# A change to a kernel

A Trainium2 kernel in raw Bass. Each change is traced through the code before it is run; then its result is given, and at the end why.

## The inputs

From the reference program:

~~~python
kernel_name = 'mk_xattn_ffn_d2_seqx_r8_d4d31c'
~~~

The reference program's inputs, by name, type and shape:

~~~text
x: float32 [16, 128, 128]
ctx_1024: float32 [16, 128, 128]
L0_xattn_Wq: float32 [128, 8]
L0_xattn_bq: float32 [8]
L0_xattn_Wout: float32 [128, 128]
L0_xattn_bout: float32 [128]
L0_ffn_fc1_A: float32 [32, 128, 64]
L0_ffn_fc1_B: float32 [32, 64, 512]
L0_ffn_fc2_A: float32 [32, 512, 64]
L0_ffn_fc2_B: float32 [32, 64, 128]
L0_ffn_fc1_logits: float32 [32]
L0_ffn_fc2_logits: float32 [32]
L1_xattn_Wq: float32 [128, 128]
L1_xattn_bq: float32 [128]
L1_xattn_Wk: float32 [128, 128]
L1_xattn_bk: float32 [128]
L1_xattn_Wv: float32 [128, 128]
L1_xattn_bv: float32 [128]
L1_xattn_Wo: float32 [128, 128]
L1_xattn_bo: float32 [128]
L1_ffn_w_r1: float32 [128, 32]
L1_ffn_b_r1: float32 [32]
L1_ffn_w_r2: float32 [32, 8]
L1_ffn_b_r2: float32 [8]
L1_ffn_w_h1: float32 [128, 32]
L1_ffn_b_h1: float32 [32]
L1_ffn_w_h2: float32 [32, 1]
L1_ffn_b_h2: float32 [1]
L1_ffn_expert_w1: float32 [8, 256, 64]
L1_ffn_expert_b1: float32 [8, 64]
L1_ffn_expert_w2: float32 [8, 64, 384]
L1_ffn_expert_b2: float32 [8, 384]
L1_ffn_w_s1: float32 [256, 64]
L1_ffn_b_s1: float32 [64]
L1_ffn_w_s2: float32 [64, 384]
L1_ffn_b_s2: float32 [384]
L1_ffn_shared_weight: float32 []
L1_ffn_w_f1: float32 [128, 256]
L1_ffn_b_f1: float32 [256]
L1_ffn_w_f2: float32 [256, 128]
L1_ffn_b_f2: float32 [128]
L1_ffn_integration_weight: float32 [128]
L1_ffn_mu: float32 [128]
~~~

## The kernel

This version passes the check below. Parts that the changes do not touch are left out, as marked.

~~~python
import numpy as np
import concourse.bass as bass
from concourse import mybir
from contextlib import ExitStack
B, S, D = 16, 128, 128
T = B * S
CH = 512
NCH = T // CH
BPC = CH // S
DH, HEADS = 8, 16
NF = S // 2 + 1
TOPK = int(2 * np.log(256))
PRIM, RANK, FF = 32, 64, 512
KC = PRIM * RANK // 128
FT = FF // 128
E, H, HT = 8, 64, 4
ITER = 2
EPS = 1e-5
NEG = -3.0e38
ORDER = (0, 7, 1, 2, 3, 4, 5, 6)
TILES = ((0, None), (1, 0), (1, 1), (2, 0), (2, 1), (3, 0), (3, 1))
NT = len(TILES)
PACK_A = [("wv", 128, D), ("wq8", 128, DH), ("bq8", 128, DH), ("log1", 128, PRIM), ("log2", 128, PRIM),
# ... lines 24 to 26 left out
VK = D + DH
VB = CH // VK
VG = -(-B // VB)
PACK_B = [("ew1", 128, 2 * E * H), ("ws1", 128, 4 * H), ("wq", 128, D),
# ... lines 31 to 36 left out
PACK_C = [("ew2", 128, HT * 3 * D), ("ws2", 128, 3 * D), ("eb2", 128, 3 * D)]
def columns(layout):
    at, out = 0, {}
    for name, rows, cols in layout:
        out[name] = (rows, at, cols)
        at += cols
    return out, at
def build(nc, d_xtok, d_xT, d_ctxT, d_packA, d_packB, d_packC, d_a1, d_b1, d_a2, d_b2, d_out):
    F, BF, U32 = mybir.dt.float32, mybir.dt.bfloat16, mybir.dt.uint32
    FR = mybir.dt.float32r
    ALU, ACT, AX = mybir.AluOpType, mybir.ActivationFunctionType, mybir.AxisListType
# ... lines 48 to 50 left out
    SCALE = 1.0 / float(np.sqrt(np.float32(D)))
    ctx = ExitStack()
    with ctx:
        def sb(name, shape, dt=F):
            return ctx.enter_context(nc.sbuf_tensor(name, shape, dt))
        sems = {}
        def sem(name):
            if name not in sems:
                sems[name] = ctx.enter_context(nc.semaphore(name))
            return sems[name]
        xtok_at = (nc.sbuf_base + 31) // 32 * 32
        xtok_f = sb("xtok", [128, B * D])
        xtok = xtok_f[:, :].rearrange("p (b d) -> p b d", b=B)
        xT = sb("xT", [128, T])
        ctxT_at = (nc.sbuf_base + 31) // 32 * 32
        ctxT = sb("ctxT", [128, T])
# ... lines 67 to 75 left out
        PIECE = KC * 128
        ring_at = nc.sbuf_base
        ring = sb("ring", [128, 5 * PIECE])
        def b1_piece(i):
            return ring[:, i * PIECE:(i + 1) * PIECE].rearrange("p (k n) -> p k n", n=FF)
        def a2_piece(f):
            at = (f + 4) % 5
            return ring[:, at * PIECE:(at + 1) * PIECE].rearrange("p (k n) -> p k n", k=KC)
        KP = PIECE // FF
        def A(name, a=0, b=None):
            r, at, n = colA[name]
            return pA[0:r, at + a:at + (n if b is None else b)]
        def W(name, a=0, b=None):
            r, at, n = colB[name]
            return pB[0:r, at + a:at + (n if b is None else b)]
        ps = ctx.enter_context(nc.psum_tensor("ps", [128, 8 * CH], F))
# ... lines 92 to 143 left out
        pT = att[:, 4].rearrange("p a (b k) -> p a b k", b=BPC)
        xi = sb("xi", [128, T])
        r1 = ctxT[0:33, 0:2 * CH].rearrange("p (a n) -> p a n", a=2)
        lg = sb("lg", [128, B, E])
# ... lines 148 to 176 left out
        def C(name):
            r, at, n = colC[name]
            return packC[0:r, at:at + n]
# ... lines 180 to 187 left out
        def placed(name, cols, at):
            return nc.alloc_sbuf_tensor_at(name, [128, cols], FR, offset=at)[:, :]
# ... lines 190 to 207 left out
        rr = ctxT[:, 3 * CH:4 * CH]
        res = xT
        def ck(c):
            return slice(c * CH, (c + 1) * CH)
        ident = A("ident")
        block = ctx.enter_context(nc.Block())
        def hid_bank(s, j):
            return bank[(1, 0, 5, 0, 5)[j] if s == 0 else (6, 7)[j % 2]]
        def vk_bank(g):
            return bank[2 + g % 2][:, 0:VB * VK].rearrange("p (b n) -> p b n", b=VB)
        STEPS = ITER * NCH
        ALPHA, BETA, GATE = 0, 1, 2
        def parts(s):
            return (BETA, GATE) if s < NCH else (BETA, ALPHA, GATE)
        def group(s, i):
            return 2 * s + i if s < NCH else 2 * NCH + 3 * (s - NCH) + i
        def group_of(s, part):
            return group(s, parts(s).index(part))
        def owner(n):
            s = next(r for r in range(STEPS) if n < group(r, len(parts(r))))
            return s, parts(s)[n - group(s, 0)]
        LAST = group(STEPS - 1, 2)
        def group_ps(n):
            return ps[:, (n % 2) * 3 * CH:(n % 2 + 1) * 3 * CH].rearrange("p (k n) -> p k n", k=3)
        HC = CH // 2
        def cut(i):
            return slice(i * HC, (i + 1) * HC)
        def refined(engine, n):
            engine.wait_ge(sem("xi") if n <= NCH else sem("res"), n if n <= NCH else n - NCH)
        def masked(s):
            return hm_odd if s % 2 else hm_even
        SLOTS = NCH + 2
        LN = {("ffn", 0): 0, ("ffn", 1): 1}
        for t in range(SLOTS):
            for which, c in (("att", t - 1), ("ffn", t + 2), ("rt", t - 2)):
                if 0 <= c < NCH:
                    LN[which, c] = len(LN)
        @block.sync
        def _(sp):
            for dst, src, name in ((pA[:, :], d_packA, "in_A"),
                                   (ctxT[:, 0:T // 2], d_ctxT[:, 0:T // 2], "in_ctx_0"),
                                   (ctxT[:, T // 2:T], d_ctxT[:, T // 2:T], "in_ctx_1"),
                                   (xtok[:, :, :], d_xtok, "in_xtok"), (xT[:, :], d_xT, "in_x"),
                                   (a1[:, :, :], d_a1, "in_a1")):
                sp.dma_start(dst, src).then_inc(sem(name), 16)
            for i in range(4):
                sp.dma_start(b1_piece(i), d_b1[:, i * KP:(i + 1) * KP, :]).then_inc(sem(f"in_b1_{i}"), 16)
            sp.dma_start(b2[:, :, :], d_b2).then_inc(sem("in_b2"), 16)
            for f in range(FT):
                if f:
                    sp.wait_ge(sem("w1_piece"), f)
                sp.dma_start(a2_piece(f), d_a2[:, :, f * 128:(f + 1) * 128]).then_inc(sem(f"in_a2_{f}"), 16)
            sp.dma_start(pB[:, :], d_packB).then_inc(sem("in_B"), 16)
            sp.dma_start(packC, d_packC).then_inc(sem("in_C"), 16)
            for c in range(NCH - 1):
                sp.wait_ge(sem("res"), c + 1)
                sp.dma_start(d_out[:, ck(c)], res[:, ck(c)]).then_inc(sem("out"), 16)
            for i in range(2):
                part = slice((NCH - 1) * CH + i * HC, (NCH - 1) * CH + (i + 1) * HC)
                sp.wait_ge(sem("res"), NCH + i)
                sp.dma_start(d_out[:, part], res[:, part]).then_inc(sem("out"), 16)
            sp.wait_ge(sem("out"), 16 * (NCH + 1))
        @block.gpsimd
        def _(pool):
            pool.memset(mhalf[:, :], -0.5).then_inc(sem("mhalf"), 1)
            pool.memset(ones[:, :], 1.0).then_inc(sem("ones"), 1)
            pool.wait_ge(sem("mhalf"), 1)
            pool.wait_ge(sem("veps"), 1)
            pool.tensor_tensor(rstd[:, :], veps[:, :], mhalf[:, :], ALU.pow).then_inc(sem("rstd"), 1)
            pool.wait_ge(sem("rstd"), 1)
            pool.wait_ge(sem("v_ps"), VG)
            pool.wait_ge(sem("k_ps"), NCH)
            pool.memset(r1[32:33, :, :], 1.0).then_inc(sem("r1one"), 1)
            pool.wait_ge(sem("r1one"), 1)
            for n in range(3 * NCH):
                pool.wait_ge(sem("lve"), n + 1)
                pool.tensor_tensor(lrs[:, n % 2, :], lve[:, n % 2, :], mhalf[:, 0:BPC], ALU.pow)\
                    .then_inc(sem("lrs"), 1)
        @block.scalar
        def _(act):
            act.wait_ge(sem("lgn"), 2)
            for i, n in enumerate(("log1", "log2")):
                act.activation(lg_e[:, i, :], A(n), ACT.Exp, bias=lg_n[:, i:i + 1],
                               accum_out=lg_n[:, 2 + i:3 + i]).then_inc(sem("lge"), 1)
            act.wait_ge(sem("cw_ps"), 1)
            act.activation(cw[:, :, :], bank[1][0:NF, 0:2 * D].rearrange("p (a d) -> p a d", a=2),
                           ACT.Copy).then_inc(sem("cw"), 1)
            act.wait_ge(sem("wvo_ps"), 1)
            act.activation(A("wv"), bank[6][:, 0:D], ACT.Copy).then_inc(sem("wvo"), 1)
            for g in range(VG):
                b0, nb = g * VB, min(VB, B - g * VB)
                act.wait_ge(sem("v_ps"), g + 1)
                act.wait_ge(sem("k8"), g + 1)
                act.activation(vtok[:, b0:b0 + nb, :], vk_bank(g)[:, 0:nb, 0:D], ACT.Copy)\
                    .then_inc(sem("v"), 1)
            for c in range(NCH):
                act.wait_ge(sem("k_ps"), c + 1)
                act.activation(kT[:, ck(c)], bank[6 + c % 2][:, :], ACT.Identity, bias=A("bk"))\
                    .then_inc(sem("k"), 1)
            act.wait_ge(sem("negmax"), 1)
            act.activation(ecor[:, 0, :], cor[:, 0, :], ACT.Exp, bias=red[:, 6:7]).then_inc(sem("ecor"), 1)
            act.wait_ge(sem("w1_ps"), 1)
            act.activation(w1[:, :], bank[6][:, :], ACT.Copy).then_inc(sem("w1"), 1)
            act.wait_ge(sem("y_ps"), 1)
            act.activation(yb[:, :], bank[4][:, 0:128], ACT.Identity, bias=A("bout")).then_inc(sem("yb"), 1)
            def ln_evac(which, c, dst):
                act.wait_ge(sem("zt_ps"), LN[which, c] + 1)
                act.activation(dst, bank[6][:, :], ACT.Copy).then_inc(sem("z"), 1)
            def z_ffn(c):
                if c >= 2:
                    act.wait_ge(sem("fh_ps"), FT * (c - 1))
                ln_evac("ffn", c, zT[:, c % 2, :])
            def z_att(c):
                if c >= 1:
                    act.wait_ge(sem("q_ps"), c)
                ln_evac("att", c, z3[:, :])
            def gelus(c, tiles):
                for f in tiles:
                    act.wait_ge(sem("fh_ps"), FT * c + f + 1)
                    if c >= 2:
                        act.wait_ge(sem("fo_ps"), c - 1)
                    act.activation(hB[:, c % 2, f, :], bank[2 + f % 2][:, :], ACT.Gelu_apprx_tanh)\
                        .then_inc(sem("fh"), 1)
            def q_evac(c):
                act.wait_ge(sem("q_ps"), c + 1)
                if c == 0:
                    act.wait_ge(sem("bqs"), 1)
                if c >= 2:
                    act.wait_ge(sem("s_ps"), c - 1)
                act.activation(qT[:, c % 2, :], bank[5][:, :], ACT.Identity, bias=bqs[:, 0:1], scale=SCALE)\
                    .then_inc(sem("q"), 1)
            def exps(c):
                act.wait_ge(sem("nmax"), c + 1)
                if c >= 2:
                    act.wait_ge(sem("pn"), c - 1)
                for j in range(BPC):
                    act.activation(prob[:, c % 2, j, :], bank[7][:, j * S:(j + 1) * S], ACT.Exp,
                                   bias=nmax[:, c % 2, j:j + 1], accum_out=psum_[:, c % 2, j:j + 1])\
                        .then_inc(sem("prob"), 1)
            def r1_gelu(c):
                act.wait_ge(sem("r1_ps"), c + 1)
                if c >= 2:
                    act.wait_ge(sem("lg_ps"), c - 1)
                act.activation(r1[0:32, c % 2, :], bank[4][0:32, :], ACT.Gelu, bias=W("br1"))\
                    .then_inc(sem("r1"), 1)
            def second_exp(c, n=1):
                act.wait_ge(sem("dl"), c + n)
                t = slice(c * BPC, (c + n) * BPC)
                act.activation(rt[:, 6, t], rt[:, 4, t], ACT.Exp).then_inc(sem("de"), 1)
            def expand_evac(c, ba, bb):
                for k in range(2):
                    act.wait_ge(sem("idx_ps"), 2 * c + k + 1)
                    act.activation(idx[:, c, k, :], bank[(ba, bb)[k]][:, :], ACT.Copy)\
                        .then_inc(sem("idx"), 1)
            def weights_evac(c, ba, bb):
                for k in range(2):
                    act.wait_ge(sem("c_ps"), 2 * c + k + 1)
                    act.activation(cb[:, c, k, :], bank[(ba, bb)[k]][:, :], ACT.Copy).then_inc(sem("cb"), 1)
# ... lines 366 to 399 left out
            for t in range(SLOTS):
# ... lines 401 to 434 left out
                if q:
                    ln_evac("rt", t - 2, xi[:, ck(t - 2)])
                if q:
                    r1_gelu(t - 2)
# ... lines 439 to 442 left out
            def state_high(s):
                c = s % NCH
                act.wait_ge(sem("hid_ps"), 5 * s)
                if s >= NCH:
                    act.wait_ge(sem("xi"), c + 1)
                act.activation(x_hi, xi[:, ck(c)], ACT.Copy).then_inc(sem("xhi"), 1)
                if s >= NCH:
                    act.wait_ge(sem("v1"), c + 1)
                    act.activation(v_hi, vT[:, ck(c)], ACT.Copy).then_inc(sem("vhi"), 1)
            def refine1(s):
                for j in range(2):
                    act.wait_ge(sem("f1_ps"), 2 * s + j + 1)
                    if s >= 1:
                        act.wait_ge(sem("f2_ps"), s)
                    act.activation(fh[:, j, :], bank[7 - j], ACT.Gelu, bias=W("bf1", j, j + 1))\
                        .then_inc(sem("fhg"), 1)
            def halt1(s):
                act.wait_ge(sem("h1_ps"), s + 1)
                if s >= 1:
                    act.wait_ge(sem("h2_ps"), s)
                    refined(act, s)
                act.activation(h1, bank[7], ACT.Gelu, bias=W("bh1")).then_inc(sem("h1f"), 1)
                act.activation(h1s, bank[7], ACT.Gelu, bias=W("bh1")).then_inc(sem("h1"), 1)
            def refine2(s):
                act.wait_ge(sem("f2_ps"), s + 1)
                if s >= 1:
                    refined(act, s)
                act.activation(rr, bank[7], ACT.Identity, bias=bfi[:, 0:1], scale=iwh[:, 0:1])\
                    .then_inc(sem("rr"), 1)
                act.wait_ge(sem("h2_ps"), s + 1)
                act.activation(th, bank[6], ACT.Tanh, bias=bh2h[:, 0:1], scale=0.5)\
                    .then_inc(sem("th"), 1)
            def squashed(s, part):
                n = group_of(s, part)
                if s >= 1:
                    act.wait_ge(sem("xn"), s)
                if part == BETA:
                    if s >= NCH:
                        act.wait_ge(sem("xi"), s % NCH + 1)
                    else:
                        act.wait_ge(sem("z"), LN["rt", s] + 1)
                    act.activation(ne, xi[:, ck(s % NCH)], ACT.Identity, bias=W("mu"), scale=-1.0)\
                        .then_inc(sem("ne"), 1)
                act.wait_ge(sem("part_ps"), n + 1)
                out = (al, bg[:, 0], bg[:, 1])[part]
                f, scale, bias = (ACT.Softplus, 1.0, W("bs2", BETA, BETA + 1)) if part == BETA else \
                    (ACT.Tanh, 0.5, bs2h[:, part:part + 1])
                act.activation(out[:, 0], group_ps(n)[:, 0], f, scale=scale, bias=bias).then_inc(sem("squash"), 1)
                act.activation(out[:, 1:3], group_ps(n)[:, 1:3], f, scale=scale).then_inc(sem("squash"), 1)
            def last_gate():
                n = group_of(STEPS - 1, GATE)
                for k in range(2):
                    act.wait_ge(sem("stream_ps"), k + 1)
                    act.activation(bg[:, 1, k], group_ps(n)[:, k, :], ACT.Tanh, scale=0.5,
                                   bias=0.0 if k else bs2h[:, GATE:GATE + 1]).then_inc(sem("stream"), 1)
                act.wait_ge(sem("stream_ps"), 3)
                for i in range(2):
                    act.activation(bg[:, 1, 2, cut(i)], group_ps(n)[:, 2, cut(i)], ACT.Tanh, scale=0.5)\
                        .then_inc(sem("stream"), 1)
            def last_hidden(i):
                act.wait_ge(sem("lf_ps"), 3 * i + 1)
                if i == 0:
                    act.wait_ge(sem("h2_ps"), STEPS - 1)
                act.activation(h1[0:32, cut(i)], bank[3 * i][0:32, 0:HC], ACT.Gelu, bias=W("bh1")[0:32])\
                    .then_inc(sem("lfh"), 1)
                for j in range(2):
                    act.wait_ge(sem("lf_ps"), 3 * i + j + 2)
                    act.activation(fh[:, j, cut(i)], bank[3 * i + j + 1][:, 0:HC], ACT.Gelu,
                                   bias=W("bf1", j, j + 1)).then_inc(sem("lfh"), 1)
            def last_halt(i):
                act.wait_ge(sem("lh2_ps"), i + 1)
                if i == 0:
                    act.wait_ge(sem("res"), NCH - 1)
                act.activation(th[:, cut(i)], bank[1 + i][:, 0:HC], ACT.Tanh, bias=bh2h[:, 0:1], scale=0.5)\
                    .then_inc(sem("lth"), 1)
            act.wait_ge(sem("consts"), 4)
            for s in range(STEPS):
                if s + 1 < STEPS:
                    hidden_gelus(s + 1)
                if s == 0:
                    second_exp(NCH - 2, 2)
                if s == 1:
                    weights_evac(NCH - 1, 7, 6)
                if s >= 2:
                    refine2(s - 2)
                squashed(s, BETA)
                if s + 2 < STEPS:
                    state_high(s + 2)
                if s >= 1:
                    refine1(s - 1)
                if s == 0:
                    expand_evac(NCH - 1, 7, 6)
                    weights_evac(NCH - 2, 7, 6)
                if s >= 1:
                    halt1(s - 1)
                squashed(s, parts(s)[1])
                if NCH <= s < STEPS - 1:
                    squashed(s, GATE)
            last_gate()
            refine2(STEPS - 2)
            for i in range(2):
                last_hidden(i)
            for i in range(2):
                last_halt(i)
        @block.vector
        def _(dve):
            chain = [0]
            def link(ins):
                chain[0] += 1
                ins.then_inc(sem("dve_chain"), 1)
                dve.wait_ge(sem("dve_chain"), chain[0])
            dve.wait_ge(sem("in_A"), 16)
            for i, n in enumerate(("log1", "log2")):
                dve.tensor_reduce(lg_n[:, i:i + 1], A(n), AX.X, ALU.max, negate=True)\
                    .then_inc(sem("lgn"), 1)
            dve.wait_ge(sem("bvo_ps"), 1)
            dve.tensor_tensor(bvo[:, :], bank[7][:, 0:1], A("bo"), ALU.add).then_inc(sem("bvo"), 1)
            for g in range(VG):
                b0, nb = g * VB, min(VB, B - g * VB)
                dve.wait_ge(sem("v_ps"), g + 1)
                dve.tensor_tensor(qk[:, 1, b0 * DH:(b0 + nb) * DH].rearrange("p (b c) -> p b c", c=DH),
                                  vk_bank(g)[:, 0:nb, D:VK],
                                  A("bq8").unsqueeze(1).to_broadcast([128, nb, DH]), ALU.add)\
                    .then_inc(sem("k8"), 1)
            dve.wait_ge(sem("in_xtok"), 16)
            for b in range(B):
                dve.bn_stats(st[:, b, :], xtok[:, b, :]).then_inc(sem("st"), 1)
            for b in range(B):
                dve.wait_ge(sem("st"), b + 1)
                dve.bn_aggr(mv[:, b, :], st[:, b, :]).then_inc(sem("mv"), 1)
            dve.wait_ge(sem("mv"), B)
            dve.tensor_scalar(veps[:, :], mv[:, :, 1], EPS, None, ALU.add).then_inc(sem("veps"), 1)
            dve.wait_ge(sem("lge"), 2)
            link(dve.reciprocal(lg_n[:, 4:6], lg_n[:, 2:4]))
            for i in range(2):
                for half in range(2):
                    p = slice(64 * half, 64 * half + 64)
                    dve.tensor_scalar(wcol[p, i, :], lg_e[p, i, half:PRIM:2], lg_n[p, 4 + i:5 + i], None,
                                      ALU.mult).then_inc(sem("wcol"), 1)
            dve.wait_ge(sem("wcol"), 4)
            dve.wait_ge(sem("in_a1"), 16)
            dve.tensor_tensor(a1[:, :, :], a1[:, :, :], wcol[:, 0, :].unsqueeze(2).to_broadcast([128, KC, D]),
                              ALU.mult).then_inc(sem("a1s"), 1)
            dve.wait_ge(sem("q8_ps"), 1)
            qps = bank[0][:, 0:128].rearrange("p (b c) -> p b c", c=DH)
            colsum = bank[0][:, 256:264].unsqueeze(1).to_broadcast([128, B, DH])
            mean = mv[:, :, 0:1].to_broadcast([128, B, DH])
            bq_b = A("bq8").unsqueeze(1).to_broadcast([128, B, DH])
            link(dve.tensor_tensor(qt[:, 0], colsum, mean, ALU.mult))
            link(dve.tensor_tensor(qt[:, 1], qps, qt[:, 0], ALU.subtract))
            dve.wait_ge(sem("rstd"), 1)
            link(dve.tensor_tensor(qt[:, 2], qt[:, 1], rstd[:, :].unsqueeze(2).to_broadcast([128, B, DH]),
                                   ALU.mult))
# ... lines 596 to 650 left out
            for c in range(NCH):
                xv = xT[:, ck(c)].rearrange("p (b h c) -> p b h c", b=BPC, h=HEADS)
                yv = yb[:, c * BPC * DH:(c + 1) * BPC * DH].rearrange("p (b c) -> p b c", b=BPC)\
                    .unsqueeze(2).to_broadcast([128, BPC, HEADS, DH])
# ... lines 655 to 667 left out
            def ln_scale(which, c):
                n = LN[which, c]
                t = bank[n % 2]
                dve.wait_ge(sem("lrs"), n + 1)
                if n >= 2:
                    dve.wait_ge(sem("zt_ps"), n - 1)
                for j in range(BPC):
                    dve.tensor_scalar(ztok[:, n % 2, j, :], t[:, j * D:(j + 1) * D], lmv[:, n % 2, j, 0:1],
                                      lrs[:, n % 2, j:j + 1], ALU.subtract, ALU.mult)\
                        .then_inc(sem("ztok"), 1)
            def ffn_add(c):
                dve.wait_ge(sem("fo_ps"), c + 1)
                dve.tensor_tensor(xT[:, ck(c)], bank[4][:, :], xT[:, ck(c)], ALU.add)\
                    .then_inc(sem("x2"), 1)
            def att_max(c):
                dve.wait_ge(sem("s_ps"), c + 1)
                dve.tensor_reduce(nmax[:, c % 2, :], bank[7][:, :].rearrange("p (b k) -> p b k", b=BPC),
                                  AX.X, ALU.max, negate=True).then_inc(sem("nmax"), 1)
            def att_norm(c):
                dve.wait_ge(sem("prob"), BPC * (c + 1))
                link(dve.reciprocal(prec[:, c % 2, :], psum_[:, c % 2, :]))
                if c >= 2:
                    dve.wait_ge(sem("pt_ps"), c - 1)
                dve.tensor_tensor(pn[:, c % 2], prob[:, c % 2],
                                  prec[:, c % 2, :].unsqueeze(2).to_broadcast([128, BPC, S]), ALU.mult)\
                    .then_inc(sem("pn"), 1)
            def att_pt(c):
                dve.wait_ge(sem("pt_ps"), c + 1)
                if c >= 2:
                    dve.wait_ge(sem("o_ps"), c - 1)
                dve.tensor_copy(pT[:, c % 2], bank[5][:, :].rearrange("p (b k) -> p b k", b=BPC))\
                    .then_inc(sem("pT"), 1)
            def att_add(c):
                dve.wait_ge(sem("o_ps"), c + 1)
                dve.scalar_tensor_tensor(xT[:, ck(c)], bank[7][:, :], bvo[:, 0:1], xT[:, ck(c)],
                                         ALU.add, ALU.add).then_inc(sem("x3"), 1)
            def route(c):
                t = slice(c * BPC, (c + 1) * BPC)
                iota = W("iota").unsqueeze(1).to_broadcast([128, BPC, E])
                def spread(i):
                    return rt[:, i, t].unsqueeze(2).to_broadcast([128, BPC, E])
# ... lines 709 to 725 left out
                link(dve.tensor_tensor(rt[:, 5, t], rt[:, 1, t], rt[:, 3, t], ALU.is_lt))
            def weigh(c, n=1):
                t = slice(c * BPC, (c + n) * BPC)
                pq, sq = pq_2[:, :, 0:n * BPC], sq_2[:, :, 0:n * BPC]
                dve.wait_ge(sem("de"), c + 1)
                link(dve.tensor_scalar(pq[:, 1, :], rt[:, 6, t], 1.0, None, ALU.add))
                link(dve.reciprocal(pq[:, 0, :], pq[:, 1, :]))
                link(dve.tensor_tensor(pq[:, 1, :], rt[:, 6, t], pq[:, 0, :], ALU.mult))
                link(dve.tensor_scalar(pq[:, :, :], pq[:, :, :], swc[:, 3:4], None, ALU.mult))
                link(dve.tensor_tensor(sq[:, :, :], pq[:, :, :],
                                       rt[:, 5, t].unsqueeze(1).to_broadcast([128, 2, n * BPC]), ALU.mult))
                link(dve.tensor_tensor(pq[:, :, :], pq[:, :, :], sq[:, :, :], ALU.subtract))
                for k in range(2):
                    dve.tensor_tensor(cf2[:, k, t], sq[:, k, :], pq[:, 1 - k, :], ALU.add)\
                        .then_inc(sem("cf2"), 1)
            def slot_masks(c):
                dve.wait_ge(sem("idx"), 2 * c + 2)
                for k in range(2):
                    p = slice(64 * k, 64 * k + 64)
                    dve.tensor_scalar(m72[p, ck(c)], idx[p, c, k, :], W("bias_expert")[p], None, ALU.is_equal)\
                        .then_inc(sem("m72"), 1)
            def kept(s, j):
                c = s % NCH
                dve.wait_ge(sem("hid"), HT * s + j + 1)
                if j == 1:
                    dve.wait_ge(sem("idx"), 2 * (c + 1))
                if s >= 1 or j == 3:
                    dve.wait_ge(sem("hlo"), HT * s + (0, -1, 2)[j - 1])
                dve.scalar_tensor_tensor(hm[j % 2], idx[:, c, :, :], W("tile_expert", j, j + 1),
                                         hid[:, j, :].unsqueeze(1).to_broadcast([128, 2, CH]),
                                         ALU.is_equal, ALU.mult).then_inc(sem("hm"), 1)
            def lower(s, j):
                out = masked(s)
                if j == 0:
                    dve.wait_ge(sem("hid"), HT * s + 1)
                    dve.wait_ge(sem("hhi_0"), s + 1)
                    if s >= 2:
                        dve.wait_ge(sem("part_ps"), group(s - 1, 0))
                if j:
                    i = slice(2 * j - 1, 2 * j + 1)
                    dve.wait_ge(sem("hm"), (HT - 1) * s + j)
                    dve.tensor_copy(out[:, 0, i, :], hm[j % 2]).then_inc(sem("hhi"), 1)
                    dve.wait_ge(sem("hhi"), (HT - 1) * s + j)
                    dve.tensor_tensor(out[:, 1, i, :], hm[j % 2], out[:, 0, i, :].bitcast(F), ALU.subtract)\
                        .then_inc(sem("hlo"), 1)
                else:
                    dve.tensor_tensor(out[:, 1, 0, :], hid[:, 0, :], out[:, 0, 0, :].bitcast(F), ALU.subtract)\
                        .then_inc(sem("hlo"), 1)
            def state_split(s):
                c = s % NCH
                if s >= 1:
                    dve.wait_ge(sem("hid_ps"), 5 * s)
                if s < 2:
                    dve.tensor_copy(x_hi, xi[:, ck(c)]).then_inc(sem("xhi"), 1)
                dve.wait_ge(sem("xhi"), s + 1)
                dve.tensor_tensor(x_lo, xi[:, ck(c)], x_hi.bitcast(F), ALU.subtract).then_inc(sem("xlo"), 1)
                if s >= NCH:
                    dve.wait_ge(sem("vhi"), c + 1)
                    dve.tensor_tensor(v_lo, vT[:, ck(c)], v_hi.bitcast(F), ALU.subtract).then_inc(sem("vlo"), 1)
            def hidden_masked(s, next_state):
                kept(s, 1)
                if s == 1:
                    weigh(NCH - 2, 2)
                kept(s, 2)
                lower(s, 0)
                lower(s, 1)
                kept(s, 3)
                lower(s, 2)
                if next_state:
                    state_split(s + 1)
                shared_halves(s)
                lower(s, 3)
            def shared_halves(s):
                dve.wait_ge(sem("hs"), s + 1)
                dve.wait_ge(sem("hsu"), s + 1)
                dve.tensor_tensor(hsh[64:128, s % 2, :], hs[64:128, :], hsh[64:128, s % 2, :].bitcast(F),
                                  ALU.subtract).then_inc(sem("hsl"), 1)
            ln_stats("ffn", 0)
            ln_scale("ffn", 0)
            def consts():
                dve.wait_ge(sem("in_B"), 16)
                dve.tensor_scalar(bqs[:, :], W("bq"), SCALE, None, ALU.mult).then_inc(sem("bqs"), 1)
                dve.tensor_scalar(iwh[:, :], W("iw"), 0.5, None, ALU.mult).then_inc(sem("consts"), 1)
                dve.tensor_scalar(bfi[:, :], W("bf2"), W("iw"), 0.5, ALU.mult, ALU.mult).then_inc(sem("consts"), 1)
                dve.tensor_scalar(bh2h[:, :], W("bh2"), 0.5, None, ALU.mult).then_inc(sem("consts"), 1)
                dve.tensor_copy(others[:, :], W("others")).then_inc(sem("others"), 1)
                dve.tensor_scalar(bs2h[:, :], W("bs2"), 0.5, None, ALU.mult).then_inc(sem("consts"), 1)
            def shared_share():
                dve.wait_ge(sem("swe"), 1)
                link(dve.tensor_scalar(swc[:, 1:2], swc[:, 0:1], 1.0, None, ALU.add))
                link(dve.reciprocal(swc[:, 2:3], swc[:, 1:2]))
                link(dve.tensor_scalar(swc[:, 3:4], swc[:, 2:3], -1.0, 1.0, ALU.mult, ALU.add))
            def bias_parts():
                dve.wait_ge(sem("in_C"), 16)
                bias, sel = C("eb2"), "sel_e"
                link(dve.tensor_copy(piece[:, 0, 0:3 * D], bias))
                link(dve.tensor_tensor(brem[:, 0:3 * D], bias, piece[:, 0, 0:3 * D], ALU.subtract))
                link(dve.tensor_copy(piece[:, 1, 0:3 * D], brem[:, 0:3 * D]))
                link(dve.tensor_tensor(brem[:, 3 * D:6 * D], brem[:, 0:3 * D], piece[:, 1, 0:3 * D],
                                       ALU.subtract))
                link(dve.tensor_copy(piece[:, 2, 0:3 * D], brem[:, 3 * D:6 * D]))
                link(dve.tensor_scalar(bp_e[:, :], piece[:, 0, 0:3 * D], W(sel, 0, 1), None, ALU.mult))
                link(dve.scalar_tensor_tensor(bp_e[:, :], piece[:, 1, 0:3 * D], W(sel, 1, 2), bp_e[:, :],
                                              ALU.mult, ALU.add))
                dve.scalar_tensor_tensor(bp_e[:, :], piece[:, 2, 0:3 * D], W(sel, 2, 3), bp_e[:, :],
                                         ALU.mult, ALU.add).then_inc(sem("bp"), 1)
            def weights_low():
                dve.wait_ge(sem("ew2_hi"), 2)
                dve.tensor_tensor(ew2_lo[:, :], C("ew2"), ew2_hi[:, :].bitcast(F), ALU.subtract)\
                    .then_inc(sem("ew2_lo"), 1)
                dve.tensor_tensor(ws2_lo[:, :], C("ws2"), ws2_hi[:, :].bitcast(F), ALU.subtract)\
                    .then_inc(sem("ew2_lo"), 1)
            consts()
            ln_stats("ffn", 1)
            ln_scale("ffn", 1)
            bias_parts()
            weights_low()
            for t in range(SLOTS):
                f, a, q, x = (0 <= t - i < NCH for i in range(4))
                if t + 2 < NCH:
                    ln_stats("ffn", t + 2)
                if q:
                    att_add(t - 2)
                if t + 2 < NCH:
                    ln_scale("ffn", t + 2)
                if x and not f:
                    slot_masks(t - 3)
                if q:
                    ln_stats("rt", t - 2)
                if t == SLOTS - 1:
                    kept(0, 1)
                    lower(0, 0)
                if a:
                    att_max(t - 1)
# ... lines 860 to 881 left out
                if t == 3:
                    dve.wait_ge(sem("z"), LN["rt", 0] + 1)
                    state_split(0)
                if f:
                    ln_stats("att", t)
# ... lines 887 to 892 left out
            kept(0, 3)
            state_split(1)
            lower(0, 2)
            shared_halves(0)
# ... lines 897 to 899 left out
            def last_factors():
                s, c = STEPS - 1, NCH - 1
                v = vT[:, ck(c)]
                def twice(a):
                    return a.unsqueeze(1).to_broadcast([128, 2, CH])
                dve.wait_ge(sem("part_ps"), group(s - 1, 2) + 1)
                link(dve.scalar_tensor_tensor(last_w[:, 0, 1:3], cb[:, c], 0.5, twice(v), ALU.mult, ALU.mult))
                link(dve.tensor_scalar(last_w[:, 0, 0], v, swc[:, 2:3], 0.5, ALU.mult, ALU.mult))
                dve.wait_ge(sem("ne"), s + 1)
                link(dve.tensor_tensor(last_w[:, 1, 1:3], cb[:, c], twice(ne), ALU.mult))
                link(dve.tensor_scalar(last_w[:, 1, 0], ne, swc[:, 2:3], None, ALU.mult))
            def stepped(s):
                c, it2 = s % NCH, s >= NCH
                x, v = xi[:, ck(c)], vT[:, ck(c)]
                def thrice(a):
                    return a.unsqueeze(1).to_broadcast([128, 3, CH])
                if s == STEPS - 1:
                    dve.wait_ge(sem("squash"), 2 * group_of(s, BETA) + 2)
                    link(dve.tensor_tensor(bg[:, 0], bg[:, 0], last_w[:, 1], ALU.mult))
                    dve.wait_ge(sem("squash"), 2 * group_of(s, ALPHA) + 2)
                    link(dve.scalar_tensor_tensor(al, al, 1.0, last_w[:, 0], ALU.add, ALU.mult))
                    link(dve.tensor_tensor(al, al, bg[:, 0], ALU.add))
                    return
                dve.wait_ge(sem("ne"), s + 1)
                dve.wait_ge(sem("squash"), 2 * group_of(s, BETA) + 2)
                if it2:
                    link(dve.tensor_tensor(bg[:, 0], bg[:, 0], thrice(ne), ALU.mult))
                    dve.wait_ge(sem("squash"), 2 * group_of(s, ALPHA) + 2)
                    link(dve.scalar_tensor_tensor(al, al, 1.0, thrice(v), ALU.add, ALU.mult))
                    link(dve.scalar_tensor_tensor(al, al, 0.5, bg[:, 0], ALU.mult, ALU.add))
                    link(dve.tensor_tensor(al[:, 1:3], al[:, 1:3], cb[:, c], ALU.mult))
                    dve.wait_ge(sem("squash"), 2 * group_of(s, GATE) + 2)
                    link(dve.scalar_tensor_tensor(bg[:, 1], bg[:, 1], 1.0, al, ALU.add, ALU.mult))
                    both = bg[:, 1]
                    link(dve.scalar_tensor_tensor(both[:, 0], both[:, 0], swc[:, 2:3], both[:, 1],
                                                  ALU.mult, ALU.add))
                    link(dve.tensor_tensor(both[:, 0], both[:, 0], both[:, 2], ALU.add))
                else:
                    dve.wait_ge(sem("squash"), 2 * group_of(s, GATE) + 2)
                    dve.wait_ge(sem("cb"), 2 * (c + 1))
                    link(dve.tensor_tensor(bg[:, 0, 1:3], bg[:, 0, 1:3], cb[:, c], ALU.mult))
                    link(dve.scalar_tensor_tensor(bg[:, 1], bg[:, 1], 1.0, bg[:, 0], ALU.add, ALU.mult))
                    link(dve.scalar_tensor_tensor(bg[:, :, 0], bg[:, :, 0], swc[:, 2:3], bg[:, :, 1],
                                                  ALU.mult, ALU.add))
                    link(dve.tensor_tensor(bg[:, :, 0], bg[:, :, 0], bg[:, :, 2], ALU.add))
                    dve.tensor_tensor(v, bg[:, 0, 0], ne, ALU.mult).then_inc(sem("v1"), 1)
                    link(dve.tensor_tensor(bg[:, 1, 0], bg[:, 1, 0], ne, ALU.mult))
                if s >= 1:
                    dve.wait_ge(sem("h1_ps"), s)
                dve.scalar_tensor_tensor(xn, bg[:, 1, 0], 0.05, x, ALU.mult, ALU.add).then_inc(sem("xn"), 1)
            def last_stepped():
                s = STEPS - 1
                x, g = xi[:, ck(s % NCH)], bg[:, 1]
                for k in range(2):
                    dve.wait_ge(sem("stream"), k + 1)
                    link(dve.scalar_tensor_tensor(g[:, k], g[:, k], 1.0, al[:, k], ALU.add, ALU.mult))
                    link(dve.scalar_tensor_tensor(g[:, 0], g[:, k], 0.05, g[:, 0] if k else x, ALU.mult, ALU.add))
                dve.wait_ge(sem("h1_ps"), s)
                for i in range(2):
                    dve.wait_ge(sem("stream"), 3 + i)
                    link(dve.scalar_tensor_tensor(g[:, 2, cut(i)], g[:, 2, cut(i)], 1.0, al[:, 2, cut(i)],
                                                  ALU.add, ALU.mult))
                    dve.scalar_tensor_tensor(xn[:, cut(i)], g[:, 2, cut(i)], 0.05, g[:, 0, cut(i)],
                                             ALU.mult, ALU.add).then_inc(sem("xn"), 1)
            def last_refine():
                c = (NCH - 1) * CH
                for i in range(2):
                    dve.wait_ge(sem("lth"), i + 1)
                    link(dve.tensor_scalar(th[:, cut(i)], th[:, cut(i)], 1.0, iwh[:, 0:1], ALU.add, ALU.mult))
                for i in range(2):
                    out = slice(c + i * HC, c + (i + 1) * HC)
                    dve.wait_ge(sem("lf2_ps"), i + 1)
                    link(dve.scalar_tensor_tensor(rr[:, cut(i)], bank[3 * i][:, 0:HC], W("bf2"), th[:, cut(i)],
                                                  ALU.add, ALU.mult))
                    dve.tensor_tensor(res[:, out], xT[:, out], rr[:, cut(i)], ALU.add).then_inc(sem("res"), 1)
            def refine(s):
                c = s % NCH
                dve.wait_ge(sem("rr"), s + 1)
                dve.wait_ge(sem("th"), s + 1)
                link(dve.scalar_tensor_tensor(rr, th, 1.0, rr, ALU.add, ALU.mult))
                if s < NCH:
                    dve.tensor_tensor(xi[:, ck(c)], xi[:, ck(c)], rr, ALU.add).then_inc(sem("xi"), 1)
                    dve.wait_ge(sem("xi"), s + 1)
                    link(dve.tensor_tensor(xT[:, ck(c)], xT[:, ck(c)], xi[:, ck(c)], ALU.add))
                else:
                    dve.tensor_tensor(res[:, ck(c)], xT[:, ck(c)], rr, ALU.add).then_inc(sem("res"), 1)
            def state_next_split(s):
                dve.wait_ge(sem("xn"), s + 1)
                if s >= 1:
                    refined(dve, s)
                dve.tensor_copy(xn_hi, xn).then_inc(sem("xnhi"), 1)
                dve.wait_ge(sem("xnhi"), s + 1)
                dve.tensor_tensor(xn_lo, xn, xn_hi.bitcast(F), ALU.subtract).then_inc(sem("xnlo"), 1)
            def halt_low(s):
                dve.wait_ge(sem("h1"), s + 1)
                dve.tensor_tensor(h1s[32:64, :], h1[32:64, :], h1s[32:64, :].bitcast(F), ALU.subtract)\
                    .then_inc(sem("h1lo"), 1)
            for s in range(STEPS):
                if s >= 1:
                    stepped(s - 1)
                if s >= 2:
                    refine(s - 2)
                if s >= 1:
                    state_next_split(s - 1)
                if s + 1 < STEPS:
                    hidden_masked(s + 1, s + 2 < STEPS)
                if s == STEPS - 1:
                    last_factors()
                if s >= 1:
                    halt_low(s - 1)
                if s == 0:
                    slot_masks(NCH - 1)
            stepped(STEPS - 1)
            last_stepped()
            refine(STEPS - 2)
            last_refine()
        @block.tensor
        def _(pe):
            def mm(out, lhsT, rhs, start=True, stop=True):
                return pe.matmul(out, lhsT, rhs, start=start, stop=stop)
            pe.wait_ge(sem("ones"), 1)
            pe.wait_ge(sem("in_A"), 16)
            mm(bank[1][0:NF, 0:D], A("cl"), A("wout"))
            mm(bank[1][0:NF, D:2 * D], A("sl"), A("wout")).then_inc(sem("cw_ps"), 1)
            mm(bank[0][:, 256:264], ones[:, :], A("wq8"))
            mm(bank[6][:, 0:D], A("wv"), A("wo")).then_inc(sem("wvo_ps"), 1)
            mm(bank[7][:, 0:1], A("wo"), A("bv")).then_inc(sem("bvo_ps"), 1)
            pe.wait_ge(sem("wvo"), 1)
            pe.wait_ge(sem("in_ctx_0"), 16)
            for g in range(VG):
                if g * VB + VB > B // 2:
                    pe.wait_ge(sem("in_ctx_1"), 16)
                if g >= 2:
                    pe.wait_ge(sem("v"), g - 1)
                    pe.wait_ge(sem("k8"), g - 1)
                for j in range(min(VB, B - g * VB)):
                    b = g * VB + j
                    last = mm(vk_bank(g)[:, j, :], ctxT[:, b * S:(b + 1) * S],
                              pA[:, colA["wv"][1]:colA["wv"][1] + VK])
                last.then_inc(sem("v_ps"), 1)
            for c in range(NCH):
                if c >= 2:
                    pe.wait_ge(sem("k"), c - 1)
                if c == 1:
                    pe.wait_ge(sem("bvo"), 1)
                mm(bank[6 + c % 2][:, :], A("wk"), ctxT[:, ck(c)]).then_inc(sem("k_ps"), 1)
            pe.wait_ge(sem("in_x"), 16)
            for b in range(B):
                last = mm(bank[0][:, b * DH:(b + 1) * DH], xT[:, b * S:(b + 1) * S], A("wq8"))
            last.then_inc(sem("q8_ps"), 1)
            def compose_w1(i):
                pe.wait_ge(sem(f"in_b1_{i}"), 16)
                for k in range(i * KP, (i + 1) * KP):
                    last = mm(bank[6][:, :], a1[:, k, :], b1_piece(i)[:, k % KP, :],
                              start=k == 0, stop=k == KC - 1)
                last.then_inc(sem("w1_ps" if i == KC // KP - 1 else "w1_piece"), 1)
# ... lines 1056 to 1072 left out
            def compose_w2(f):
                pe.wait_ge(sem(f"in_a2_{f}"), 16)
                for k in range(KC):
                    last = mm(bank[7][:, f * D:(f + 1) * D], a2_piece(f)[:, k, :], b2[:, k, :],
                              start=k == 0, stop=k == KC - 1)
                if f == FT - 1:
                    last.then_inc(sem("w2_ps"), 1)
            def ln_tok(which, c, ready):
                n = LN[which, c]
                pe.wait_ge(sem(ready), c + 1)
                if n >= 2:
                    pe.wait_ge(sem("ztok"), BPC * (n - 1))
                for j in range(BPC):
                    t = c * BPC + j
                    last = pe.transpose(bank[n % 2][:, j * 128:(j + 1) * 128], xT[:, t * 128:(t + 1) * 128],
                                        ident)
                last.then_inc(sem("tok_ps"), 1)
            FILL = {("att", 0): 5, ("att", 1): 4, ("att", 2): 9, ("rt", 2): 2, ("rt", 3): 14}
            def busy(n, out):
                for _ in range(n):
                    pe.wait_ge(sem("ew2_hi"), 1)
                    mm(out, ew2_hi[:, 0:D], ew2_hi[:, 0:CH])
            def ln_zt(which, c):
                n = LN[which, c]
                if n == 0:
                    pe.wait_ge(sem("w1"), 1)
                else:
                    pe.wait_ge(sem("z"), n)
                busy(FILL.get((which, c), 0), bank[6])
                pe.wait_ge(sem("ztok"), BPC * (n + 1))
                for j in range(BPC):
                    last = pe.transpose(bank[6][:, j * 128:(j + 1) * 128], ztok[:, n % 2, j, :], ident)
                last.then_inc(sem("zt_ps"), 1)
            def ffn_up(c, tiles):
                pe.wait_ge(sem("z"), LN["ffn", c] + 1)
                for f in tiles:
                    n = FT * c + f
                    if n >= 2:
                        pe.wait_ge(sem("fh"), n - 1)
                    mm(bank[2 + f % 2][:, :], w1[:, f * 128:(f + 1) * 128], zT[:, c % 2, :])\
                        .then_inc(sem("fh_ps"), 1)
            def ffn_down(c, tiles):
                if c >= 1:
                    pe.wait_ge(sem("x2"), c)
                if c >= 3:
                    pe.wait_ge(sem("lg"), c - 2)
                for f in tiles:
                    pe.wait_ge(sem("fh"), FT * c + f + 1)
                    last = mm(bank[4][:, :], w2[:, f, :], hB[:, c % 2, f, :],
                              start=f == 0, stop=f == FT - 1)
                if f == FT - 1:
                    last.then_inc(sem("fo_ps"), 1)
            def q_proj(c):
                pe.wait_ge(sem("z"), LN["att", c] + 1)
                if c >= 1:
                    pe.wait_ge(sem("pT"), c)
                mm(bank[5][:, :], W("wq"), z3[:, :]).then_inc(sem("q_ps"), 1)
            def scores(c):
                pe.wait_ge(sem("q"), c + 1)
                if c >= 1:
                    pe.wait_ge(sem("x3"), c)
                for j in range(BPC):
                    b = c * BPC + j
                    last = mm(bank[7][:, j * S:(j + 1) * S], qT[:, c % 2, j * S:(j + 1) * S],
                              kT[:, b * S:(b + 1) * S])
                last.then_inc(sem("s_ps"), 1)
            def probs_t(c):
                pe.wait_ge(sem("pn"), c + 1)
                for j in range(BPC):
                    last = pe.transpose(bank[5][:, j * S:(j + 1) * S], pn[:, c % 2, j, :], ident)
                last.then_inc(sem("pt_ps"), 1)
            def att_v(c):
                pe.wait_ge(sem("pT"), c + 1)
                for j in range(BPC):
                    b = c * BPC + j
                    last = mm(bank[7][:, j * S:(j + 1) * S], vtok[:, b, :], pT[:, c % 2, j, :])
                last.then_inc(sem("o_ps"), 1)
            def router1(c):
                pe.wait_ge(sem("z"), LN["rt", c] + 1)
                pe.wait_ge(sem("x2"), min(c + 3, NCH))
                if c >= 1:
                    pe.wait_ge(sem("lg"), c)
                mm(bank[4][0:32, :], W("wr1"), xi[:, ck(c)]).then_inc(sem("r1_ps"), 1)
            def router2(c):
                pe.wait_ge(sem("r1"), c + 1)
                for j in range(BPC):
                    last = mm(bank[4][:, j * E:(j + 1) * E], r1[:, c % 2, j * 128:(j + 1) * 128], W("wr2"))
                last.then_inc(sem("lg_ps"), 1)
            def expand(c, ba, bb):
                pe.wait_ge(sem("tif"), 2 * c + 2)
                for k in range(2):
                    for j in range(BPC):
                        t = c * BPC + j
                        last = pe.transpose(bank[(ba, bb)[k]][:, j * 128:(j + 1) * 128],
                                            tif[:, t, k:k + 1].to_broadcast([128, 128]), ident)
                    last.then_inc(sem("idx_ps"), 1)
            def expand_weights(c, ba, bb):
                pe.wait_ge(sem("cf2"), 2 * (min(c, NCH - 2) + 1))
                for k in range(2):
                    pe.wait_ge(sem("idx"), 2 * c + k + 1)
                    for j in range(BPC):
                        t = c * BPC + j
                        last = pe.transpose(bank[(ba, bb)[k]][:, j * 128:(j + 1) * 128],
                                            cf2[:, k, t:t + 1].to_broadcast([128, 128]), ident)
                    last.then_inc(sem("c_ps"), 1)
            def hidden(s, tiles=range(HT + 1)):
# ... lines 1179 to 1183 left out
                for j in tiles:
# ... lines 1185 to 1199 left out
                    if j == 0:
                        pe.wait_ge(sem("others"), 1)
                        pe.wait_ge(sem("m72"), 2 * (c + 1))
                        mm(out, others[:, :], m72[:, ck(c)], stop=False)
                    mm(out, w1x_hi[:, w], x_hi, start=j > 0, stop=False)
                    mm(out, w1x_lo[:, w], x_hi, start=False, stop=False)
# ... lines 1206 to 1294 left out
            def controls(s, part, before=None, between=None):
# ... lines 1296 to 1301 left out
                h = hsh[:, s % 2, :]
                rows_last = part == BETA
                def weights(w, j):
                    return w[:, j * 3 * D + part * D:j * 3 * D + (part + 1) * D]
                def shared(first):
                    pe.wait_ge(sem("hsl"), s + 1)
                    last = mm(sh, ws2_hi[:, o], h, start=first, stop=not first)
                    if n == LAST:
                        last.then_inc(sem("stream_ps"), 1)
                def row_tiles(first):
# ... lines 1312 to 1314 left out
                    w_hi, w_lo = weights(ew2_hi, 0), weights(ew2_lo, 0)
                    mm(lo, bp_e[top, o], m72[top, ck(c)], start=first, stop=False)
                    mm(hi, bp_e[bot, o], m72[bot, ck(c)], start=first, stop=False)
                    mm(lo, w_hi[top, :], m[top, 0, 0, :], start=False, stop=False)
                    mm(hi, w_hi[bot, :], m[bot, 0, 0, :], start=False, stop=False)
# ... lines 1320 to 1360 left out
            def halt_a(s):
                pe.wait_ge(sem("fhg"), 2 * s + 1)
                mm(bank[7], wh1_hi, xn_hi, stop=False)
                mm(bank[7], wh1_lo, xn_hi, start=False, stop=False)
                mm(bank[7], wh1_hi, xn_lo, start=False).then_inc(sem("h1_ps"), 1)
# ... lines 1366 to 1377 left out
            for s in range(STEPS):
# ... lines 1379 to 1382 left out
                def weights_3():
                    pe.wait_ge(sem("hid"), 3 * HT)
                    pe.wait_ge(sem("hsu"), 3)
                    expand_weights(NCH - 1, 7, 6)
                def weights_2():
                    pe.wait_ge(sem("idx"), 2 * NCH)
                    expand_weights(NCH - 2, 7, 6)
                def refinement():
                    refine_a(s - 1)
                def halt():
                    halt_a(s - 1)
                controls(s, BETA, between=weights_3 if s == 1 else None)
                if s == 0:
                    pe.wait_ge(sem("hid"), 2 * HT)
# ... lines 1397 to 1420 left out
def kernel(**inputs):
# ... lines 1422 to 1425 left out
    def col(a, rows=128):
        return np.ascontiguousarray(a.reshape(-1, rows).T)
    def rep(a):
        return np.ascontiguousarray(np.broadcast_to(a.reshape(1, -1), (128, a.size)))
# ... lines 1430 to 1443 left out
    def thrice(a, starts):
        out = np.zeros((128, a.shape[1]), f32)
        for start in starts:
            for q in range(3):
                out[start + q * a.shape[0]:start + (q + 1) * a.shape[0]] = a
        return out
    def halves(a):
        return np.concatenate([a, a], axis=-1)
# ... lines 1452 to 1454 left out
    parts.update(
# ... lines 1456 to 1460 left out
        wh1=np.tile(x("w_h1"), (1, 4)), wh1f=x("w_h1"), bh1=np.tile(col(x("b_h1"), 32), (4, 1)),
# ... lines 1462 to 1471 left out
    def pack(layout):
        at, total = columns(layout)
        out = np.zeros((128, total), f32)
        for name, (rows, a, cols) in at.items():
            out[0:rows, a:a + cols] = parts[name]
        return out
    def rows(a):
        return np.ascontiguousarray(a.reshape(KC, 128, -1).transpose(1, 0, 2))
    arrays = {
        "xtok": np.ascontiguousarray(g["x"].transpose(1, 0, 2)),
        "xT": np.ascontiguousarray(g["x"].transpose(2, 0, 1).reshape(D, T)),
        "ctxT": np.ascontiguousarray(g["ctx_1024"].transpose(2, 0, 1).reshape(D, T)),
        "packA": pack(PACK_A), "packB": pack(PACK_B), "packC": pack(PACK_C),
# ... lines 1485 to 1491 left out
    args = [nc.dram_tensor(k, a.shape, mybir.dt.from_np(a.dtype), kind="ExternalInput").ap()
            for k, a in arrays.items()]
    out = nc.dram_tensor("outT", (D, T), mybir.dt.float32, kind="ExternalOutput").ap()
# ... lines 1495 to 1499 left out
~~~

## The check

Each version is built for the chip and then run in the instruction-level simulator with its race detector on. The run must end, and the outputs must be finite and agree with the reference within bounds. A version can fail by a data race, a semaphore race, a deadlock, NaN or inf, wrong values, a read of memory that it has not written, or a refusal by the build. The simulator fills memory that was never written with NaN and refuses most reads of bytes that still belong to an earlier tile.

## Change 1, to the kernel above

~~~diff
--- before.py
+++ after.py
@@ -283,6 +283,9 @@
                 pool.wait_ge(sem("lve"), n + 1)
                 pool.tensor_tensor(lrs[:, n % 2, :], lve[:, n % 2, :], mhalf[:, 0:BPC], ALU.pow)\
                     .then_inc(sem("lrs"), 1)
+            for s in range(NCH):
+                pool.wait_ge(sem("xi"), s + 1)
+                pool.dma_start(xT[:, ck(s)], xi[:, ck(s)], accum_op=ALU.add).then_inc(sem("xsum"), 16)
         @block.scalar
         def _(act):
             act.wait_ge(sem("lgn"), 2)
@@ -525,9 +528,9 @@
                     weights_evac(NCH - 1, 7, 6)
                 if s >= 2:
                     refine2(s - 2)
-                squashed(s, BETA)
                 if s + 2 < STEPS:
                     state_high(s + 2)
+                squashed(s, BETA)
                 if s >= 1:
                     refine1(s - 1)
                 if s == 0:
@@ -787,12 +790,12 @@
                 if s == 1:
                     weigh(NCH - 2, 2)
                 kept(s, 2)
+                if next_state:
+                    state_split(s + 1)
                 lower(s, 0)
                 lower(s, 1)
                 kept(s, 3)
                 lower(s, 2)
-                if next_state:
-                    state_split(s + 1)
                 shared_halves(s)
                 lower(s, 3)
             def shared_halves(s):
@@ -966,6 +969,7 @@
                 for i in range(2):
                     dve.wait_ge(sem("lth"), i + 1)
                     link(dve.tensor_scalar(th[:, cut(i)], th[:, cut(i)], 1.0, iwh[:, 0:1], ALU.add, ALU.mult))
+                dve.wait_ge(sem("xsum"), 16 * NCH)
                 for i in range(2):
                     out = slice(c + i * HC, c + (i + 1) * HC)
                     dve.wait_ge(sem("lf2_ps"), i + 1)
@@ -979,9 +983,8 @@
                 link(dve.scalar_tensor_tensor(rr, th, 1.0, rr, ALU.add, ALU.mult))
                 if s < NCH:
                     dve.tensor_tensor(xi[:, ck(c)], xi[:, ck(c)], rr, ALU.add).then_inc(sem("xi"), 1)
-                    dve.wait_ge(sem("xi"), s + 1)
-                    link(dve.tensor_tensor(xT[:, ck(c)], xT[:, ck(c)], xi[:, ck(c)], ALU.add))
                 else:
+                    dve.wait_ge(sem("xsum"), 16 * (c + 1))
                     dve.tensor_tensor(res[:, ck(c)], xT[:, ck(c)], rr, ALU.add).then_inc(sem("res"), 1)
             def state_next_split(s):
                 dve.wait_ge(sem("xn"), s + 1)
~~~

### Trace

1. The hunks, in order.
- Pool: after the `lrs` loop, four `pool.dma_start(xT[:, ck(s)], xi[:, ck(s)], accum_op=ALU.add)`, s = 0..3, each behind `xi >= s+1`, each adding 16 to the new semaphore `xsum`.
- ACT loop: `state_high(s + 2)` moves ahead of `squashed(s, BETA)`; touches `x_hi`, `v_hi`, `hid_ps`, `xi`, `v1`, `xhi`, `vhi`.
- DVE `hidden_masked`: `state_split(s + 1)` moves ahead of `lower(s, 0)`; touches `x_lo`, `v_lo`, `hid_ps`, `xhi`, `vhi`.
- `last_refine`: adds a wait `xsum >= 64`.
- `refine`: drops the wait `xi >= s+1` and the linked add `xT += xi`; the else branch gains `xsum >= 16*(c+1)`.

2. Is the DMA legal? It is issued from GpSimd, both sides are fp32 SBUF of shape [128, 512], and the rows are contiguous. The Trainium skill, "DMA: Bandwidth & Descriptors", ties accumulate during DMA to the GpSimd queue, which this is. No new tensor is allocated.

3. Who wrote its operands? `xi[:, ck(s)]` is last written by `refine(s)`, whose add increments `xi`, and the pool waits for `s+1`. For s >= 4 `refine` writes only `res`, so `xi` is not rewritten. `xT[:, ck(s)]` was last written by `att_add`, which leads through `ln_tok("rt")`, `ln_evac` and the `xi` chain to that same increment. `res = xT`, and its chunk c is written only after the `xsum` wait. The output DMA waits on `res`. The destination is safe only if that `xsum` wait means what it intends.

4. ACT reorder, by trip. s=0: `state_high(2)` waits `hid_ps >= 10`, meaning hidden(1) is done; `hidden_gelus(1)` precedes it on the same queue. s=2: `state_high(4)` waits `xi >= 1` and `v1 >= 1`. DVE iteration 2 runs `refine(0)` after `stepped(1)` and needs `rr`, `th` from `refine2(0)`, which ACT issues just before. `stepped(1)` needs squashes of ACT iteration 1. s=5: `state_high(7)` waits `xi >= 4`, from `refine(3)` in DVE iteration 5, after `stepped(4)` and `refine2(3)`. None of these needs `squashed(s, BETA)` of the same trip, so the printed lines close no cycle.

5. DVE reorder. In iteration s, `state_split(s+2)` waits `hid_ps >= 5(s+2)` and `xhi >= s+3`, now before `lower(s+1, 0..2)`. `xhi` comes from ACT `state_high(s+2)`, now ahead of `squashed(s, BETA)`. A cycle needs what that call waits for, hidden(s+1) on PE or `state_high(s+2)` on ACT, to depend on DVE work now behind it, such as `hlo` of step s+1. The waits of `hidden`, `hidden_gelus` and `controls` are mostly left out. `x_lo` is overwritten only after `hid_ps >= 5*s`, a wait that moves with the call. The counts `hlo`, `hm`, `hhi` keep their order.

6. The dropped wait `xi >= s+1` on DVE. Later DVE reads of `xi[:, ck(c)]`: `state_split(4)` waits `xhi >= 5`, which ACT raises after `xi >= 1`. `stepped(4)` waits `ne >= 5`, raised after `xi >= s % NCH + 1`. `state_next_split(s)` calls `refined(dve, s)`. Each read stays ordered behind the write.

7. When do the DMAs issue and when are they awaited? DMA c issues after `refine(c)`, in DVE iterations 2, 3, 4, 5. The waits come in `refine(4)` at iteration 6 (16), `refine(5)` at iteration 7 (32), `refine(6)` after the loop (48), and `last_refine` (64). The totals reach 64, so no wait starves.

8. Does `xsum >= 16` mean DMA 0 landed? The pool loop holds only `pool.wait_ge(sem("xi"), s + 1)`; no line waits on `xsum` between issues. By iteration 6 all four `xi` increments exist, so all four DMAs may have been issued, and nothing orders DMA 1 after the completion of DMA 0. The same skill page states that each of the 16 engines posts its own +1, and that with two DMAs in flight on one semaphore a later DMA's early completions can fill the count meant for the earlier one. So 16 can be met by different increments, and so can 32 and 48. Only 64 is unambiguous. The passing code's shared `out` semaphore is waited only at its full total, 80, which is a different case.

9. What follows from it: `refine(4)` reads and writes `xT[:, ck(0)]` with no established order to DMA 0's accumulate. That data race lies behind the wait and arises from it. In time DMA 0 has four iterations to finish, so wrong values are unlikely.

10. Weighing. The ambiguous waits on `xsum` follow from printed lines on every schedule. A deadlock from step 5 would come earlier but has no support in the printed lines. The first fault expected is the semaphore race at `dve.wait_ge(sem("xsum"), 16 * (c + 1))` with c = 0, with the data race on `xT` as the second reading. The version is forecast to fail.

Verdict before the run: it fails with a semaphore race (chance of passing: 14 in 100).

### Result

The version failed with a semaphore race.

~~~text
SemaphoreRace: DVE (I-1789) waits for semaphore $130 xsum >= 16, which can be met by Pool (I-135) (incremented it to 16) and also by Pool (I-141) (incremented it to 64): on hardware the wait may pass after either.
~~~

## Trying a fix

Step 8 found this fault: the `xsum >= 16` of I-1789 is the c = 0 wait in `refine`, and the two Pool increments, to 16 and 64, come from accumulating DMAs left unordered. Making Pool await each full count before the next issue orders them without extra semaphores.

~~~diff
--- before.py
+++ after.py
@@ -286,4 +286,6 @@
             for s in range(NCH):
                 pool.wait_ge(sem("xi"), s + 1)
+                if s:
+                    pool.wait_ge(sem("xsum"), 16 * s)
                 pool.dma_start(xT[:, ck(s)], xi[:, ck(s)], accum_op=ALU.add).then_inc(sem("xsum"), 16)
         @block.scalar
~~~

DMA s+1 now issues only after `xsum` holds 16*(s+1), so its increments follow all those counted by the matching wait on DVE. Chunk c has then landed before `refine` or `last_refine` reads it. The totals stay 16, 32, 48 and 64, and Pool waits only on earlier DMAs, so the patch closes no cycle. The remaining risk is a second fault in the moved `state_high` or `state_split`, whose PE counterparts are left out. Chance of passing: 84 in 100.

The patched version passed the check.

The run confirms that the awaited `xsum` counts cure the semaphore race, and the two moved calls pass with them; the patched version was not run on a chip. The added wait orders more than the data needs: the four DMAs touch separate chunks, so the patch gives up any overlap between them for the sake of one shared semaphore. No run tested the moves of `state_high` and `state_split` alone.

## Why change 1 failed

The deciding rule comes from the Trainium skill, "DMA: Bandwidth & Descriptors": a DMA's increments are posted by engines that finish independently, so a count shows that a DMA's data landed only where it cannot be reached without all of that DMA's increments. Before the change no DMA took part: the add into `xT` ran on DVE inside `link`, which waits on `dve_chain` before DVE goes on.

By that page the hazard is real on a chip, though for chunk 0 only if DMA 0 is still in flight four DVE iterations after its release (not run).

The trace in hindsight. Step 8 decided it. Step 3 is wrong that `refine` writes only `res` for s >= 4: it also writes `rr`, inside `link`; its conclusion that `xi` is not rewritten holds. Step 5 rested on the left-out `hidden` and `controls`; the patched version keeps both reorders and its run ends, so the doubt about a deadlock is settled for the simulator. The same run accepts the DMA of step 2 and the dropped `xi` wait of step 6. The unordered access to `xT[:, ck(0)]` in step 9 is closed as well: with Pool held back, 16 in `xsum` can come from DMA 0 alone. The waits at 32 and 48, which the message does not name, are mended by the same line, and the wait at 64 needed no change.

To carry over. When a change moves work onto several DMAs that increment one semaphore, check every wait below the full total: such a wait shows that its DMAs landed only if every increment that it does not count is ordered after the wait, or after the increments that it counts.
